# A change to a kernel

A Trainium2 kernel in raw Bass. Each change is traced through the code before it is run; then its result is given, and at the end why.

## The inputs

From the reference program:

~~~python
kernel_name = 'mk_xattn_ffn_d2_seqx_r8_9327f2'
~~~

The reference program's inputs, by name, type and shape:

~~~text
x: float32 [128, 64, 128]
ctx_1024: float32 [128, 64, 128]
L0_xattn_Wq: float32 [128, 128]
L0_xattn_bq: float32 [128]
L0_xattn_Wo: float32 [128, 128]
L0_xattn_bo: float32 [128]
L0_ffn_centroids: float32 [64, 128]
L0_ffn_expert_biases: float32 [64]
L0_ffn_Ws_up: float32 [128, 64]
L0_ffn_Ws_down: float32 [64, 128]
L0_ffn_W_up: float32 [64, 128, 64]
L0_ffn_W_down: float32 [64, 64, 128]
L1_xattn_Wq: float32 [128, 128]
L1_xattn_bq: float32 [128]
L1_xattn_Wk: float32 [128, 128]
L1_xattn_bk: float32 [128]
L1_xattn_Wv: float32 [128, 128]
L1_xattn_bv: float32 [128]
L1_xattn_Wo: float32 [128, 128]
L1_xattn_bo: float32 [128]
L1_ffn_weight: float32 [128, 128]
L1_ffn_ln_gamma: float32 [128]
L1_ffn_ln_beta: float32 [128]
~~~

## The kernel

This version passes the check below. Parts that the changes do not touch are left out, as marked.

~~~python
from contextlib import ExitStack
import numpy as np
import concourse.bass as bass
from concourse import mybir
F32 = mybir.dt.float32
F32R = mybir.dt.float32r
BF16 = mybir.dt.bfloat16
F16 = mybir.dt.float16
I32 = mybir.dt.int32
ALU = mybir.AluOpType
ACT = mybir.ActivationFunctionType
AX = mybir.AxisListType
P = 128
S = 64
D = 128
TILES = 64
H = 16
HD = D // H
E = 64
# ... lines 20 to 27 left out
def at_least(eng, sem, value):
    if isinstance(value, int) and value <= 0:
        return
    eng.wait_ge(sem, value)
# ... lines 32 to 35 left out
def pipeline(eng, count, lag, unroll, step, looped=None):
# ... lines 37 to 39 left out
    looped = count if looped is None else looped
    with eng.Fori(first // unroll, looped // unroll) as g:
        for r in range(unroll):
            step(g * unroll + r, r)
    for t in range(looped, count + lag):
# ... lines 45 to 53 left out
def attention(nc, cst, dram, x, ctxT, x_res, raw, held, norms, routing, shared, sem, n_tiles=TILES):
    peeled = 16
    looped = n_tiles - 16
    pieces = looped // 4 - peeled // 4
    piece = PAIRS * P // pieces
    with ExitStack() as mem:
# ... lines 60 to 64 left out
        mv = sb("a_mv", [P, 2, 2])
        ve = sb("a_ve", [P, 2, 1])
        rstd = sb("a_rstd", [P, 2, 1])
        xn = sb("a_xn", [P, 2, D])
# ... lines 69 to 91 left out
        pj = psum("pj", [P, 4, P])
        pt_in = pj[:, 3, :]
        pj_aff = pj[:, 0:2, :].rearrange("p a (b e) -> p (a b) e", e=E)
# ... lines 95 to 106 left out
        normed = sem("a_normed")
        biased = sem("a_biased")
        turned = sem("a_turned")
# ... lines 110 to 112 left out
        v_out = sem("a_v_out")
# ... lines 114 to 146 left out
        raw_read = sem("a_raw_read")
# ... lines 148 to 151 left out
        first = [(cst["ident"][:], dram["ident"]), (cst["Wq"][:], dram["Wq"]), (cst["bqc"][:], dram["bq"].unsqueeze(1))]
# ... lines 153 to 162 left out
        with nc.Block() as block:
            @block.sync
            def _(sp):
                def step(t, r):
                    if not live(t, 0, n_tiles):
# ... lines 168 to 198 left out
                pipeline(sp, n_tiles, peeled, 4, step, looped)
# ... lines 200 to 206 left out
            def _(dve):
# ... lines 208 to 211 left out
                def aggregate(t, r):
                    wait_apart(dve, stats, 2 * t + 1, idle["dve"])
                    nc.vector.bn_aggr(mv[:, r % 2, :], st[:, r % 2, :]).then_inc(stats, 1)
                def norm(t, r):
                    at_least(dve, rstd_done, 2 * t + 2)
                    at_least(dve, turned, t - 1)
                    nc.vector.tensor_scalar(xn[:, r % 2, :], x_res[:, bass.ds(t, 1), :], mv[:, r % 2, 0:1],
                                            rstd[:, r % 2, :], ALU.subtract, ALU.mult).then_inc(normed, 1)
# ... lines 220 to 231 left out
                def scale_out(t, r):
                    at_least(dve, recip, t + 1)
                    at_least(dve, o_turned, t - 1)
                    nc.vector.tensor_tensor(o[:, r % 2], po[:, :, 0:8], rden[:, r % 2, :].unsqueeze(2).to_broadcast([P, H, HD]),
                                            ALU.mult).then_inc(scaled, 1)
# ... lines 237 to 241 left out
                def route(t, r):
                    if not isinstance(t, int):
                        return
                    if t in late:
                        late[t]()
                    if t == 10:
                        at_least(dve, added, 4)
                        norms.take_stats(x_res, 0)
                    if t == 11:
                        norms.aggregate(dve, 0, idle["dve"])
                    if t == looped + 5:
                        routing.top_of(dve, 0)
                    if t == looped + 6:
                        routing.mark(dve, 0, (0, 1))
                    if t == looped + 7:
                        routing.mark(dve, 0, (2, 3))
                    if t == looped + 8:
                        routing.compare(dve, 0)
                    if looped + 9 <= t < looped + 13:
                        routing.invert(dve, 0, t - (looped + 9))
                    if t == looped + 15:
                        routing.add_up(dve, 0)
                        routing.add_eps(dve, 0)
                        routing.normalise(dve, 0)
                order = ((invert_sum, 6), (scale_out, 6), (shift, 4), (norm, 1), (add_out, 6), (stats_of, 0),
                         (aggregate, 0), (route, 0), (row_max, 3))
                turn = in_order(order, n_tiles)
# ... lines 269 to 276 left out
                def weight_mean():
                    dve.wait_ge(w_summed, 1)
                    nc.vector.tensor_scalar(cst["beta"][:], p_beta, 1.0 / (D * D), None, ALU.mult).then_inc(w_chain, 1)
# ... lines 280 to 284 left out
                def weight_round():
                    dve.wait_ge(w_chain, 4)
                    nc.vector.tensor_scalar(cst["wt"][:], wt_raw, wabs[:], 1.5 * 2 ** 23, ALU.mult, ALU.add).then_inc(w_chain, 1)
# ... lines 288 to 294 left out
                def step(t, r):
# ... lines 296 to 309 left out
                    if isinstance(t, int) and t == n_tiles + 1:
                        at_least(dve, norms.normed, 1)
                        norms.take_stats(x_res, 1)
                    if isinstance(t, int) and t == n_tiles + 2:
# ... lines 314 to 321 left out
                pipeline(dve, n_tiles, peeled, 4, step, looped)
            @block.gpsimd
            def _(pool):
# ... lines 325 to 330 left out
                def expand(t, k):
                    at_least(pool, qk_out, t + 1)
                    at_least(pool, scored, t - 1)
                    nc.gpsimd.tensor_tensor(kx[:, k], qkT[:, k, 1].unsqueeze(2).to_broadcast([P, 2, 4, S]),
                                            cst["hmask"][:].unsqueeze(1).unsqueeze(3).to_broadcast([P, 2, 4, S]),
                                            ALU.mult).then_inc(keys, 1)
                def low_part(t, k):
                    cols = bass.ds((t // 4 - peeled // 4) * piece + (k % 2) * (piece // 2), piece // 2)
                    wait_apart(pool, high, t + k + 1, idle["pool"])
                    nc.gpsimd.tensor_tensor(cst[("wul", "wdl")[k // 2]][:, cols], raw[:, k // 2, cols],
                                            cst[("wuh", "wdh")[k // 2]][:, cols].bitcast(F32), ALU.subtract).then_inc(raw_read, 1)
                def step(t, r):
# ... lines 343 to 348 left out
                    if live(t, 3, n_tiles):
# ... lines 350 to 360 left out
                    if isinstance(t, int) and t == looped + 4:
                        routing.ends(pool, nc.gpsimd, "pool", 0)
                    if isinstance(t, int) and t == looped + 5:
                        routing.fourth_powers(pool, nc.gpsimd, "pool", 0, (0,))
                    if isinstance(t, int) and t == looped + 6:
                        routing.fourth_powers(pool, nc.gpsimd, "pool", 0, (1,))
                    if isinstance(t, int) and t == looped + 7:
                        routing.denominator(pool, nc.gpsimd, "pool", 0)
                    if isinstance(t, int) and t == looped + 8:
                        routing.low_part(pool, 0, 0)
                    if isinstance(t, int) and t == looped + 13:
                        routing.weigh_all(pool, nc.gpsimd, "pool", 0)
                    if isinstance(t, int) and t == looped + 14:
                        routing.weigh_top(pool, nc.gpsimd, "pool", 0)
                    if live(t, 0, n_tiles):
                        at_least(pool, stats, 2 * t + 2)
                        wait_apart(pool, normed, t - 1, idle["pool"])
                        nc.gpsimd.tensor_scalar(ve[:, r % 2, :], mv[:, r % 2, 1:2], 1e-5, None, ALU.add).then_inc(rstd_done, 1)
                        at_least(pool, rstd_done, 2 * t + 1)
                        nc.gpsimd.tensor_tensor(rstd[:, r % 2, :], ve[:, r % 2, :], cst["mhalf"][:], ALU.pow).then_inc(rstd_done, 1)
                    if live(t, 5, n_tiles):
                        at_least(pool, normed, t - 4)
                        nc.gpsimd.tensor_tensor(x_res[:, bass.ds(t - 5, 1), :], x_res[:, bass.ds(t - 5, 1), :],
                                                cst["boe"][:].unsqueeze(1), ALU.add).then_inc(biased, 1)
                    if isinstance(t, int) and t == looped + 16:
                        routing.gates_of(pool, nc.gpsimd, "pool", 0)
                def part(level):
                    return cst["ident"][0:3, level:level + 1]
                def bias_high():
                    pool.wait_ge(tables_landed, 16 * len(tables))
                    pool.wait_ge(o_bias_out, 1)
                    nc.gpsimd.tensor_scalar(braw[:, 0:2, :], braw[:, 0:2, :], float(S), None, ALU.mult).then_inc(parts, 1)
                    pool.wait_ge(parts, 1)
# ... lines 394 to 399 stand in the diff
                def bias_middle():
                    pool.wait_ge(parts, 4)
                    nc.gpsimd.tensor_copy(bpart[:], braw).then_inc(parts, 1)
                    pool.wait_ge(parts, 5)
                    nc.gpsimd.tensor_tensor(braw, braw, bpart[:], ALU.subtract).then_inc(parts, 1)
                def bias_add():
                    pool.wait_ge(parts, 6)
                    nc.gpsimd.tensor_scalar(bpart[:], bpart[:], part(1), None, ALU.mult).then_inc(parts, 1)
                def bias_add_on():
                    pool.wait_ge(parts, 7)
                    nc.gpsimd.tensor_tensor(cst["bias3"][0:3], cst["bias3"][0:3], bpart[:], ALU.add).then_inc(parts, 1)
                def bias_low():
                    pool.wait_ge(parts, 8)
                    nc.gpsimd.tensor_scalar(bpart[:], braw, part(2), None, ALU.mult).then_inc(parts, 1)
# ... lines 414 to 416 left out
                bias_parts = {looped: bias_high, looped + 1: bias_rest, looped + 2: bias_first, looped + 3: bias_middle,
                              looped + 9: bias_add, looped + 10: bias_add_on, looped + 11: bias_low, looped + 12: bias_low_on}
                pipeline(pool, n_tiles, peeled, 4, step, looped)
# ... lines 420 to 422 left out
            def _(act):
                with nc.allow_non_contiguous_dma("biases by column, 128 words each"):
                    for dst, src in first:
                        act.dma_start(dst, src).then_inc(first_landed, 16)
                    act.wait_ge(preset_dve, 1)
                    nc.scalar.activation(warm[:], cst["mhalf"][:], ACT.Exp)
                    for dst, src in second:
                        act.dma_start(dst, src).then_inc(second_landed, 16)
                act.wait_ge(first_landed, 16 * len(first))
                def probs_out(t, r):
                    at_least(act, p_turned, 2 * t + 1)
                    at_least(act, weighed, t - 1)
                    nc.scalar.copy(pT[:, r % 2, 0:4], ppT[:, 0:4, :]).then_inc(p_out, 1)
# ... lines 436 to 451 stand in the diff
                    nc.scalar.copy(oT[:, r % 2], po_turned).then_inc(o_out, 1)
                def qk_copy(t, r):
                    at_least(act, projected, t + 1)
                    at_least(act, scored, t - 1)
                    nc.scalar.activation(qkT[:, r % 2].rearrange("p i b q -> p i (b q)"), pj[:, 0:2, :], ACT.Identity,
                                         bias=cst["bqc"][:]).then_inc(qk_out, 1)
                def v_copy(t, r):
                    if isinstance(t, int) and t == 0:
                        act.wait_ge(preset, 3)
                    at_least(act, weighed, t - 3)
                    for b in range(2):
                        for d in range(2):
                            ins = nc.scalar.copy(vx[64 * d:64 * d + 64, r % 4, :, b, d, 0:8],
                                                 pj[64 * b:64 * b + 64, 2, :].rearrange("p (a c d) -> p a c d", c=2, d=8)[:, :, d, :])
                    ins.then_inc(v_out, 1)
                def exponent(t, r):
                    at_least(act, shifted, t + 1)
                    nc.scalar.activation(prob[:, r % 2], prob[:, r % 2], ACT.Exp).then_inc(exped, 1)
                act.sem_inc(high, peeled)
                def high_part(t, k):
                    if isinstance(t, int):
                        return
                    if k == 0:
# ... lines 475 to 481 stand in the diff
                    turn(t, r)
                    if isinstance(t, int) and t == n_tiles + 2:
                        routing.gates_copy(act, pj, 0)
                    if isinstance(t, int) and t == n_tiles + 4:
                        act.wait_ge(preset_dve, 1)
                        nc.scalar.activation(warm[:], cst["mhalf"][:], ACT.Silu)
                pipeline(act, n_tiles, peeled, 4, step, looped)
            @block.tensor
            def _(pe):
                def scores(t, r):
                    at_least(pe, shifted, t)
                    at_least(pe, keys, t + 1)
                    if isinstance(t, int) and t == 0:
                        pe.wait_ge(masked, 1)
                    if isinstance(t, int) and t == 2:
                        pe.wait_ge(w_chain, 1)
                        nc.tensor.matmul(p_beta, cst["ones"][:], wabs[:], start=True, stop=True).then_inc(w_summed, 1)
                    for half in range(2):
                        for b in range(2):
                            for g in range(4):
                                rows = slice(32 * g, 32 * g + 32)
                                nc.tensor.matmul(ps[64 * b:64 * b + 64, g, :, 32 * half:32 * half + 32],
                                                 cst["maskq"][rows, half, 64 * b:64 * b + 64], cst["maskk"][rows],
                                                 start=(half == 0), stop=False)
                    for g in range(4):
                        rows = slice(32 * g, 32 * g + 32)
                        for b in range(2):
# ... lines 509 to 518 stand in the diff
                def turn_probs_on(t, r):
                    at_least(pe, p_out, 2 * t)
                    for j in range(4, 8):
                        ins = nc.tensor.transpose(ppT[:, j, :], prob[:, r % 2, 2 * j:2 * j + 2].rearrange("p a k -> p (a k)"),
                                                  cst["ident"][:])
                    ins.then_inc(p_turned, 1)
# ... lines 525 to 538 stand in the diff
                    at_least(pe, turned_out, t + 1)
                    at_least(pe, loaded[r % 4], (t // 4) * 32 + 32 if isinstance(t, int) else (t - r % 4) * 8 + 32)
                    if isinstance(t, int) and looped <= t < looped + 3:
                        pe.wait_ge((routing.half_out, routing.turned_out, routing.aff_out)[t - looped], 1)
                    nc.tensor.matmul(pj[:, 0:2, :], cst["Wq"][:], xcT[:, r % 4], start=True, stop=True)
                    nc.tensor.matmul(pj[:, 2, :], xcT[:, r % 4, 1, :], cst["Wq"][:], start=True, stop=True).then_inc(projected, 1)
                def weigh(t, r):
                    if isinstance(t, int) and t == n_tiles - 2:
                        pe.wait_ge(shifted, n_tiles)
                        pe.wait_ge(raw_read, looped - peeled)
                        pe.wait_ge(routing.x_low, 1)
                        up_ahead(nc, cst, routing, shared, range(0, 2))
                    if isinstance(t, int) and t == n_tiles - 1:
                        up_ahead(nc, cst, routing, shared, range(4, 6))
                    at_least(pe, p_out, 2 * t + 2)
                    at_least(pe, v_out, t + 1)
# ... lines 555 to 560 left out
                def out_project(t, r):
                    if isinstance(t, int) and t == n_tiles - 2:
                        up_ahead(nc, cst, routing, shared, range(2, 4))
                    if isinstance(t, int) and t == n_tiles - 1:
# ... lines 565 to 567 left out
                    if isinstance(t, int) and t == n_tiles - 1:
                        up_ahead(nc, cst, routing, shared, range(11, 12))
                order = ((weigh, 6), (turn_probs, 5), (turn_in, 2), (turn_probs_on, 5), (turn_o, 6), (project, 2),
                         (out_project, 6), (scores, 3))
                turn = in_order(order, n_tiles)
                def step(t, r):
# ... lines 574 to 582 left out
                        nc.tensor.matmul(p_bias, bv1col[:].to_broadcast([P, 3]), cst["w1T"][:, 3, :], start=True, stop=False)
                        nc.tensor.matmul(p_bias, cst["ones"][0:1, 0:3], bo1row[:], start=False, stop=True).then_inc(o_bias_made, 1)
                    if isinstance(t, int) and t == 6:
                        pe.wait_ge(o_bias_out, 1)
                    turn(t, r)
                    if isinstance(t, int) and t == 2:
                        pe.wait_ge(third_landed, 16 * len(third))
                        pe.wait_ge(broadcast, 1)
                        nc.tensor.matmul(ppT[:, 0, :], bqB[:], cst["Wo"][:], start=True, stop=False)
                        nc.tensor.matmul(ppT[:, 0, :], cst["ones"][0:1, :], borow[:], start=False, stop=True)
                        nc.tensor.transpose(ppT[:, 1, 0:E], cent[:], cst["ident"][0:E, 0:E]).then_inc(bias_made, 1)
                    if isinstance(t, int) and t == 3:
                        pe.wait_ge(weights_landed, 16 * len(late_weights))
# ... lines 596 to 604 stand in the diff
        self.nc = nc
        sb = lambda name, shape: mem.enter_context(nc.sbuf_tensor(name, shape, F32))
        self.st = sb("r_st", [P, 4, 6])
        self.mv = sb("r_mv", [P, 4, 2])
        self.ve = sb("r_ve", [P, 4])
        self.rstd = sb("r_rstd", [P, 4])
        self.xc = sb("r_xc", [P, 4, D])
        self.xn = sb("r_xn", [P, 4, D])
        self.stats = sem("r_stats")
        self.rstd_done = sem("r_rstd")
        self.centred = sem("r_centred")
        self.normed = sem("r_normed")
    def take_stats(self, x_res, c):
# ... lines 618 to 620 left out
    def aggregate(self, dve, c, idle):
        wait_apart(dve, self.stats, 2 * c + 1, idle)
        for j in range(4):
            ins = self.nc.vector.bn_aggr(self.mv[:, j, :], self.st[:, j, :])
# ... lines 625 to 629 left out
    def roots(self, pool, half, c, idle):
        ops = self.nc.gpsimd
        wait_apart(pool, self.stats, 2 * c + 2, idle)
        ops.tensor_scalar(self.ve[:], self.mv[:, :, 1], 1e-5, None, ALU.add).then_inc(self.rstd_done, 1)
        wait_apart(pool, self.rstd_done, 2 * c + 1, idle)
        ops.tensor_tensor(self.rstd[:], self.ve[:], half[:].to_broadcast([P, 4]), ALU.pow).then_inc(self.rstd_done, 1)
    def centre(self, x_res, c):
        ops = self.nc.gpsimd
        ops.tensor_tensor(self.xc[:], x_res[:, bass.ds(c * 4, 4), :], self.mv[:, :, 0:1].to_broadcast([P, 4, D]),
                          ALU.subtract).then_inc(self.centred, 1)
    def scale(self, pool, c, idle):
# ... lines 641 to 643 left out
        ops.tensor_tensor(self.xn[:], self.xc[:], self.rstd[:].unsqueeze(2).to_broadcast([P, 4, D]), ALU.mult).then_inc(self.normed, 1)
class Routing:
    SPREAD = 4
    def __init__(self, nc, mem, sem, cst, raw, norms):
        self.nc, self.cst, self.norms = nc, cst, norms
# ... lines 649 to 680 left out
        self.turned = sem("r_turned")
        self.half_out = sem("r_half_out")
        self.turned_out = sem("r_turned_out")
        self.x_low = sem("r_x_low")
        self.affine = sem("r_affine")
        self.aff_out = sem("r_aff_out")
        self.biased_done = sem("r_biased_done")
        self.top = sem("r_top")
        self.marked = sem("r_marked")
        self.compared = sem("r_compared")
        self.powers = sem("r_powers")
        self.summed = sem("r_summed")
        self.inverted = sem("r_inverted")
# ... lines 694 to 699 stand in the diff
        self.stored = sem("r_stored")
        self.spread = [sem(f"r_spread{k}") for k in range(self.SPREAD)]
        self.idle = {e: sem(f"r_idle_{e}") for e in ("dve", "act", "pool", "sp", "pe")}
    def turn_in(self, pe, pt, c):
        at_least(pe, self.norms.normed, c + 1)
        at_least(pe, self.g_out, c)
        for j in range(4):
            ins = self.nc.tensor.transpose(pt[:, j, :], self.norms.xn[:, j, :], self.cst["ident"][:])
        ins.then_inc(self.turned, 1)
# ... lines 709 to 717 stand in the diff
    def await_turned(self, eng, c):
        wait_apart(eng, self.turned, c + 1, self.idle["pool"])
    def turned_copy(self, act, pt, c):
        at_least(act, self.turned, c + 1)
        self.nc.scalar.copy(self.xs, pt[:])
    def high_part(self, act, pt, b):
        self.nc.scalar.copy(self.xh[:, b, :], pt[:].rearrange("p j t -> p (j t)")).then_inc(self.turned_out, 1)
    def low_part(self, pool, c, b):
        wait_apart(pool, self.turned_out, c + 1, self.idle["pool"])
        self.nc.gpsimd.tensor_tensor(self.xl[:, b, :], self.xs.rearrange("p j t -> p (j t)"), self.xh[:, b, :].bitcast(F32),
                                     ALU.subtract).then_inc(self.x_low, 1)
    def affinities(self, pe, pt_aff, c):
        at_least(pe, self.turned_out, c + 1)
        for j in range(4):
            ins = self.nc.tensor.matmul(pt_aff[:, j, :], self.xs[:, j, :], self.cst["centT"][:], start=True, stop=True)
        ins.then_inc(self.affine, 1)
    def affinities_out(self, act, pt_aff, c):
        at_least(act, self.affine, c + 1)
        self.nc.scalar.copy(self.aff, pt_aff)
        self.nc.scalar.activation(self.th, pt_aff, ACT.Tanh, scale=0.125).then_inc(self.aff_out, 1)
    def ends(self, eng, ops, name, c):
# ... lines 739 to 742 left out
        ops.tensor_scalar(self.uv[:, 1], self.th, -1.0, 1.0, ALU.mult, ALU.add).then_inc(self.powers, 1)
    def fourth_powers(self, eng, ops, name, c, times=(0, 1)):
        for k in times:
            wait_apart(eng, self.powers, 3 * c + 1 + k, self.idle[name])
            ops.tensor_tensor(self.uv, self.uv, self.uv, ALU.mult).then_inc(self.powers, 1)
# ... lines 748 to 767 left out
        ins = self.nc.vector.reciprocal(self.gate[:, tile, :], self.den[:, tile, :])
# ... lines 769 to 773 left out
    def weigh_all(self, eng, ops, name, c):
        wait_apart(eng, self.inverted, c + 1, self.idle[name])
        ops.tensor_tensor(self.w_all, self.uv[:, 0], self.gate, ALU.mult).then_inc(self.weighed, 1)
    def weigh_top(self, eng, ops, name, c):
        wait_apart(eng, self.compared, c + 1, self.idle[name])
        wait_apart(eng, self.weighed, 2 * c + 1, self.idle[name])
        ops.tensor_tensor(self.w_top, self.w_all, self.chosen, ALU.mult).then_inc(self.weighed, 1)
# ... lines 781 to 786 left out
    def normalise(self, dve, c):
        wait_apart(dve, self.added_up, 2 * c + 2, self.idle["dve"])
        self.nc.vector.reciprocal(self.wrec, self.wsum_e).then_inc(self.normaliser, 1)
    def gates_of(self, eng, ops, name, c):
        wait_apart(eng, self.normaliser, c + 1, self.idle[name])
        ops.tensor_tensor(self.cw, self.w_top, self.wrec.unsqueeze(2).to_broadcast([P, 4, E]), ALU.mult).then_inc(self.gates, 1)
    def turn_gates(self, pe, pt, c):
        wait_apart(pe, self.gates, c + 1, self.idle["pe"])
        wait_apart(pe, self.aff_out, c + 1, self.idle["pe"])
        for j in range(4):
            ins = self.nc.tensor.transpose(pt[0:E, j, :], self.cw[:, j, :], self.cst["ident"][:])
        ins.then_inc(self.g_turned, 1)
    def gates_copy(self, act, pt, c):
        at_least(act, self.g_turned, c + 1)
        at_least(act, self.stored, 16 * c)
        self.nc.scalar.copy(self.cwF, pt[0:E]).then_inc(self.g_out, 1)
# ... lines 803 to 818 left out
def experts(nc, cst, x_res, norms, routing, entry, y_mean, y_rstd, shared, sem, chunks=TILES // 4):
# ... lines 820 to 824 left out
    with ExitStack() as mem:
# ... lines 826 to 837 left out
        py = psum("e_py", [P, 512])
        pt = psum("e_pt", [P, 4, P])
        pt_aff = pt[:, 0:2, :].rearrange("p a (b e) -> p (a b) e", e=E)
# ... lines 841 to 872 left out
        with nc.Block() as block:
            @block.gpsimd
            def _(pool):
# ... lines 876 to 878 left out
                def y_root(c):
                    after(y_stats, 2 * c + 2)
                    nc.gpsimd.tensor_scalar(y_ve[:], y_mv[:, :, 1:2], 1e-5, None, ALU.add).then_inc(y_eps, 1)
                    nc.gpsimd.tensor_tensor(y_mean[:, bass.ds(c * 4, 4)], y_mv[:, :, 0], cst["ones"][:, 0:4],
                                            ALU.mult).then_inc(y_rooted, 1)
# ... lines 884 to 943 left out
            def _(dve):
# ... lines 945 to 948 left out
                def y_add(c):
                    at_least(dve, y_turned, c + 1)
                    nc.vector.tensor_tensor(x_res[:, bass.ds(c * 4, 4), :], x_res[:, bass.ds(c * 4, 4), :], pt[:],
# ... lines 952 to 963 left out
                def step(n, r, chunk):
                    i = r % GROUPS
                    if live(n, 0, turns) and i < FULL:
# ... lines 967 to 971 left out
                        nc.vector.tensor_tensor(flat(m[r % 3][:]), flat(pu[r % 3]), flat(gt[i % SPREAD]), ALU.mult).then_inc(gated, 1)
# ... lines 973 to 981 left out
                    if exists(c + 1):
# ... lines 983 to 996 left out
                        if i == 10:
                            routing.add_up(dve, c + 1)
                            routing.add_eps(dve, c + 1)
                            routing.normalise(dve, c + 1)
# ... lines 1001 to 1017 left out
            def _(act):
# ... lines 1019 to 1021 left out
                def step(n, r, chunk):
# ... lines 1023 to 1045 left out
                    if i == (1 if first else 0):
                        routing.turned_copy(act, pt, c + 1)
                        routing.high_part(act, pt, (r // GROUPS + 1) % 3)
                    if i == 2:
                        routing.affinities_out(act, pt_aff, c + 1)
                    if i == 13:
                        routing.gates_copy(act, pt, c + 1)
# ... lines 1053 to 1057 left out
            def _(pe):
                def turn_out(c):
                    at_least(pe, y_out, c + 1)
                    for j in range(4):
                        ins = nc.tensor.transpose(pt[:, j, :], yT[:, j * P:(j + 1) * P], cst["ident"][:])
# ... lines 1063 to 1082 left out
                def step(n, r, chunk):
# ... lines 1084 to 1097 left out
                    if i == 0 and exists(c + 1):
                        routing.turn_in(pe, pt, c + 1)
                    if i == (3 if first else 1) and exists(c + 1):
                        routing.affinities(pe, pt_aff, c + 1)
# ... lines 1102 to 1104 left out
                    if i == 13 and exists(c + 1):
                        wait_apart(pe, y_added, c, idle["pe"])
                        routing.turn_gates(pe, pt, c + 1)
# ... lines 1108 to 1126 left out
class Entry:
    def __init__(self, nc, held, ctx, sem):
        self.nc, self.ctx = nc, ctx
        self.cin = held[:, 0:1024].rearrange("p (r j d) -> p r j d", r=4, j=2)
        self.xn = held[:, 1024:1536].rearrange("p (r j d) -> p r j d", r=2, j=2)
        self.yT = held[:, 1536:2048]
        self.loaded = [sem(f"n_loaded{r}") for r in range(4)]
        self.normed = sem("n_normed")
    def load(self, sp, n):
        sp.dma_start(self.cin[:, n % 4], self.ctx[2 * n:2 * n + 2].rearrange("a p d -> p a d")).then_inc(self.loaded[n % 4], 16)
    def norm_in(self, x_res, y_mean, y_rstd, n):
        for j in range(2):
            t = 2 * n + j
            ins = self.nc.vector.tensor_scalar(self.xn[:, n % 2, j], x_res[:, t, :], y_mean[:, t:t + 1], y_rstd[:, t:t + 1],
                                               ALU.subtract, ALU.mult)
        ins.then_inc(self.normed, 1)
    def transforms(self, shared, n):
        return shared[:, n % 2].rearrange("p (j i d) -> p j i d", j=2, i=2)
    def transform(self, pe, cst, pf, n):
        pe.wait_ge(self.normed, n + 1)
        pe.wait_ge(self.loaded[n % 4], 16 * (n // 4 + 1))
        for j in range(2):
            for i, src in enumerate((self.xn[:, n % 2, j], self.cin[:, n % 4, j])):
                ins = self.nc.tensor.matmul(pf[:, j, i, :], src, cst["dft"][:, 0:P], start=True, stop=True)
        return ins
def tail(nc, cst, entry, x_res, y_mean, y_rstd, xnT, amax, shared, sem):
    N = TILES // 2
    STEPS = N + 14
    SLOTS = 8
    APART = 8
    DRAINED = N - 10
# ... lines 1158 to 1160 left out
    LAST_GROUP = N // 4 - 1
    CHAIN_STEP = N + 3
    BY_DVE = (0, 2, 4, 6)
    cin, xn = entry.cin, entry.xn
    with ExitStack() as mem:
# ... lines 1166 to 1184 left out
        mv = sb("l_mv", [P, 2, 2, 2])
        ve = sb("l_ve", [P, 2, 2])
        rstd = sb("l_rstd", [P, 2, 2])
        neg = sb("l_neg", [P, 2, 2])
# ... lines 1189 to 1196 left out
        py = psum("l_py", [P, 2, D])
        pt = psum("l_pt", [P, 2, P])
# ... lines 1199 to 1201 left out
        loaded, normed = entry.loaded, entry.normed
# ... lines 1203 to 1229 left out
        ready = sem("l_ready")
# ... lines 1231 to 1238 left out
        def on(s, lag):
            return 0 <= s - lag < N
        def group(s, lag):
            return (s - lag) // 4 if s >= lag and (s - lag) % 4 == 0 and (s - lag) // 4 < N // 4 else None
        def gated(n, i):
            slot, k = n % SLOTS, n % 4
            return nc.gpsimd.tensor_tensor(rr[:, n % 2, i].rearrange("p j (h d) -> p j h d", d=HD),
                                           qkv[:, slot, :, 3, :].rearrange("p j (h d) -> p j h d", d=HD),
                                           cf[:, (n // 4) % 2, i, 2 * k:2 * k + 2, :].unsqueeze(3).to_broadcast([P, 2, H, HD]), ALU.mult)
        with nc.Block() as block:
            @block.sync
            def _(sp):
                for n in range(4, N):
# ... lines 1252 to 1254 left out
            def _(pool):
                for s in range(STEPS):
                    if on(s, 3):
                        n = s - 3
                        pool.wait_ge(q_out, 2 * n + 2)
                        at_least(pool, summed, n - 1)
                        nc.gpsimd.tensor_tensor(pp[:, n % 2], qkv[:, n % SLOTS, :, 1, :].unsqueeze(1).to_broadcast([P, 2, 2, D]),
                                                qkv[:, n % SLOTS, :, 0:4:2, :].rearrange("p j c d -> p c j d"),
                                                ALU.mult).then_inc(products, 1)
                    if on(s, 9):
                        n = s - 9
                        pool.wait_ge(c_out, n // 4 + 1)
                        at_least(pool, inverted, n - 1)
                        gated(n, 0)
                        gated(n, 1).then_inc(mixed, 1)
# ... lines 1270 to 1280 stand in the diff
                        nc.gpsimd.tensor_scalar(y_ve[:], y_mv[:, :, 1], 1e-5, None, ALU.add).then_inc(y_rooted, 1)
                        nc.gpsimd.tensor_tensor(y_mean[:, LAST], y_mv[:, :, 0], cst["ones"][:, 0:4], ALU.mult).then_inc(y_rooted, 1)
                        pool.wait_ge(y_rooted, 2)
                        nc.gpsimd.tensor_tensor(y_rstd[:, LAST], y_ve[:], cst["mhalf"][:].to_broadcast([P, 4]),
                                                ALU.pow).then_inc(y_rooted, 1)
            @block.vector
            def _(dve):
                def top_of(g):
                    dve.wait_ge(correlated, g + 1)
                    for b in range(2):
                        ins = nc.vector.max(out=m8[:, b, :], in_=ext[:, b, :])
                    ins.then_inc(top, 1)
                def shift(g):
# ... lines 1294 to 1305 left out
                def keep(g):
                    dve.wait_ge(chosen, g + 1)
                    dve.wait_ge(exped, g + 1)
                    nc.vector.tensor_tensor(w[:], w[:], e[:], ALU.mult).then_inc(kept, 1)
# ... lines 1310 to 1315 left out
                def scale(g):
                    dve.wait_ge(recip, g + 1)
                    nc.vector.tensor_tensor(w[:], w[:], wrec[:].unsqueeze(2).to_broadcast([P, 2, S]), ALU.mult).then_inc(weights, 1)
# ... lines 1319 to 1322 left out
                def next_in(n):
                    if not 2 <= n < N:
                        return
                    if n == N - 2:
# ... lines 1327 to 1335 left out
                for s in range(STEPS):
# ... lines 1337 to 1344 left out
                    if on(s, 11):
# ... lines 1346 to 1355 left out
                        keep(LAST_GROUP)
                        add_up(LAST_GROUP)
                        invert_sum(LAST_GROUP)
                        scale(LAST_GROUP)
                    if on(s, 11):
                        n = s - 11
                        dve.wait_ge(added, n + 1)
                        at_least(dve, rooted, 2 * n - 2)
                        for j in range(2):
                            ins = nc.vector.bn_stats(st[:, n % 2, j, :], x_res[:, 2 * n + j, :])
                        ins.then_inc(stats, 1)
                        dve.wait_ge(stats, 2 * n + 1)
                        for j in range(2):
# ... lines 1369 to 1376 stand in the diff
                        add_up(g)
                        invert_sum(g)
                        scale(g)
                    if on(s, 4) and s != CHAIN_STEP:
                        sum_up(s - 4)
                    if s - 1 in BY_DVE:
                        n = s - 1
                        dve.wait_ge(transformed, n + 1)
                        at_least(dve, f_out, n)
                        at_least(dve, projected, 2 * (n - 1))
                        nc.vector.tensor_copy(xf[:, n % 2], pf[n % 2]).then_inc(f_out, 1)
                    if s == CHAIN_STEP - 1:
                        sum_up(N - 1)
                    if on(s, 13) and s - 13 < DRAINED:
                        n = s - 13
                        dve.wait_ge(z_turned, n + 1)
                        nc.vector.tensor_scalar(xnT[:, 2 * n * P:2 * (n + 1) * P], pt[:].rearrange("p j t -> p (j t)"),
                                                cst["ln_gamma"][:], cst["ln_beta"][:], ALU.mult, ALU.add).then_inc(z_out, 1)
                        largest(n)
                    if on(s, 14) and s - 14 >= DRAINED:
# ... lines 1397 to 1412 left out
            def _(act):
                for s in range(STEPS):
# ... lines 1415 to 1423 left out
                    if on(s, 1) and s - 1 not in BY_DVE:
# ... lines 1425 to 1429 left out
                    def exponent(k):
                        act.wait_ge(shifted, k + 1)
                        nc.scalar.activation(e[:], e[:], ACT.Exp).then_inc(exped, 1)
                    def factors_out():
                        act.wait_ge(c_transformed, g + 1)
                        at_least(act, mixed, 4 * (g - 1))
                        nc.scalar.copy(cf[:, g % 2].rearrange("p i t h -> p i (t h)"), pab).then_inc(c_out, 1)
                    k = group(s, 8)
                    if k is not None and k != LAST_GROUP:
                        exponent(k)
                    if s == CHAIN_STEP:
                        exponent(LAST_GROUP)
                    if on(s, 10):
                        n = s - 10
                        act.wait_ge(inverted, n + 1)
                        at_least(act, o_projected, n - 1)
# ... lines 1446 to 1464 stand in the diff
                        at_least(act, products, n - SLOTS + 1)
                        for tiles in ((0, 1), (1, 2)) if n < APART else ((0, 2),):
                            some = slice(*tiles)
                            act.wait_ge(projected, 2 * n + tiles[1])
                            nc.scalar.copy(qkv[:, n % SLOTS, some, 1:4, :], pq[:, some])
                            nc.scalar.copy(qkv[S:, n % SLOTS, some, 0, :], pq[0:S, some, 1, :])
                            nc.scalar.copy(qkv[0:S, n % SLOTS, some, 0, :], pq[S:, some, 1, :]).then_inc(q_out, tiles[1] - tiles[0])
            @block.tensor
            def _(pe):
                def correlate(k):
                    pe.wait_ge(summed, 4 * (k + 1))
                    at_least(pe, c_out, k)
                    at_least(pe, chosen, k)
# ... lines 1478 to 1483 left out
                def turn_weights(g):
                    pe.wait_ge(weights, g + 1)
                    at_least(pe, w_out, g)
                    nc.tensor.transpose(pw, w[:].rearrange("p b d -> p (b d)"), cst["ident"][:]).then_inc(w_turned, 1)
# ... lines 1488 to 1493 left out
                def stay_busy(count):
                    for _ in range(count):
                        nc.tensor.matmul(pf[0][:, 0, 0, :], cst["ident"][:], cst["ident"][:], start=True, stop=True)
                for s in range(STEPS):
                    if on(s, 11):
# ... lines 1499 to 1514 left out
                    if on(s, 1):
# ... lines 1516 to 1521 left out
                    if s == 1:
                        for j in range(4):
                            ins = nc.tensor.transpose(pd[:, j, :], entry.yT[:, j * P:(j + 1) * P], cst["ident"][:])
                        ins.then_inc(y_turned, 1)
                    if on(s, 10):
# ... lines 1527 to 1536 left out
                    if on(s, 13):
# ... lines 1538 to 1541 left out
                        for j in range(2):
                            ins = nc.tensor.transpose(pt[:, j, :], zn[:, n % 2, j, :], cst["ident"][:])
# ... lines 1544 to 1546 left out
                    if on(s, 2):
# ... lines 1548 to 1559 left out
def ternary(nc, cst, x_res, xnT, amax, out, shared, sem):
    CHUNKS = TILES // 4
    BY_DVE = (0, 1, 5, 9, 13)
    with ExitStack() as mem:
# ... lines 1564 to 1571 left out
        py = [shared[:, i].rearrange("p (j d) -> p j d", j=4) for i in range(4)]
# ... lines 1573 to 1582 left out
        with nc.Block() as block:
            @block.vector
            def _(dve):
                nc.vector.tensor_reduce(gcol[:], amax[:], AX.X, ALU.max).then_inc(chain, 1)
                dve.wait_ge(chain, 1)
                nc.vector.tensor_scalar(diag[:], cst["ident"][:], gcol[:], None, ALU.mult).then_inc(chain, 1)
# ... lines 1589 to 1592 left out
                nc.vector.tensor_scalar(bound[:, 0:1], gall[:], edge, None, ALU.mult)
                nc.vector.tensor_scalar(bound[:, 1:2], gall[:], -edge, None, ALU.mult).then_inc(chain, 1)
# ... lines 1595 to 1601 left out
                def add_rows(c, first, last, product):
                    nc.vector.scalar_tensor_tensor(res[:, c, first:last].rearrange("p j d -> p (j d)"),
                                                   product.rearrange("p j d -> p (j d)"), cst["beta"][:],
                                                   x_res[:, 4 * c + first:4 * c + last, :].rearrange("p j d -> p (j d)"),
                                                   ALU.mult, ALU.add).then_inc(summed, 1)
# ... lines 1607 to 1621 left out
            def _(pe):
                def stay_busy(count):
                    for _ in range(count):
                        nc.tensor.matmul(py[3][:, 0, :], cst["ident"][:], cst["ident"][:], start=True, stop=True)
# ... lines 1626 to 1661 left out
def host_tables():
    r = np.arange(S)
    return {
        "ident": np.eye(P, dtype=np.float32),
# ... lines 1666 to 1671 left out
def two_layers(nc, d, out):
    with ExitStack() as mem:
        def sb(name, shape, dt=F32):
            return mem.enter_context(nc.sbuf_tensor(name, shape, dt))
        def sem(name):
            return mem.enter_context(nc.semaphore(name))
        shapes = {
            "ident": ([P, P], F32), "hmask": ([P, 4], F32), "maskq": ([P, 2, P], BF16),
# ... lines 1680 to 1686 left out
        cst = {name: sb(name, shape, dt) for name, (shape, dt) in shapes.items()}
# ... lines 1688 to 1707 left out
        ternary(nc, cst, x_res, xnT2, amax, out.rearrange(rows, p=2), shared, sem)
# ... lines 1709 to 1735 left out
~~~

## The check

Each version is built for the chip and then run in the instruction-level simulator with its race detector on. The run must end, and the outputs must be finite and agree with the reference within bounds. A version can fail by a data race, a semaphore race, a deadlock, NaN or inf, wrong values, a read of memory that it has not written, or a refusal by the build. The simulator fills memory that was never written with NaN and refuses most reads of bytes that still belong to an earlier tile.

## Change 1, to the kernel above

~~~diff
--- before.py
+++ after.py
@@ -394,6 +394,7 @@
                     nc.gpsimd.tensor_copy(bpart[:], braw).then_inc(parts, 1)
                 def bias_rest():
                     pool.wait_ge(parts, 2)
+                    pool.wait_ge(normed, looped + 1)
                     nc.gpsimd.tensor_tensor(braw, braw, bpart[:], ALU.subtract).then_inc(parts, 1)
                 def bias_first():
                     nc.gpsimd.tensor_scalar(cst["bias3"][0:3], bpart[:], part(0), None, ALU.mult).then_inc(parts, 1)
@@ -436,16 +437,17 @@
                 def probs_out_on(t, r):
                     at_least(act, p_turned, 2 * t + 2)
                     nc.scalar.copy(pT[:, r % 2, 4:8], ppT[:, 4:8, :]).then_inc(p_out, 1)
+                def routed_copy(t, r):
+                    if isinstance(t, int) and t == looped:
+                        act.wait_ge(raw_read, looped - peeled)
+                    if isinstance(t, int) and looped <= t < looped + 2:
+                        routing.pair_out(act, pj, t - looped)
+                    if isinstance(t, int) and t == looped + 2:
+                        routing.affinities_out(act, pj_aff, 0)
                 def turned_copy(t, r):
                     at_least(act, turned, t + 1)
                     at_least(act, projected, t - 3)
                     nc.scalar.copy(xcT[:, r % 4, 0, :], pt_in).then_inc(turned_out, 1)
-                    if isinstance(t, int) and t == looped:
-                        act.wait_ge(raw_read, looped - peeled)
-                    if isinstance(t, int) and looped <= t < looped + 2:
-                        routing.pair_out(pj, t - looped)
-                    if isinstance(t, int) and t == looped + 2:
-                        routing.affinities_out(act, pj_aff, 0)
                 def o_copy(t, r):
                     at_least(act, o_turned, t + 1)
                     at_least(act, wo_done, t - 1)
@@ -475,7 +477,7 @@
                         at_least(act, raw_landed, 16 * 10)
                     cols = bass.ds(((t - k) // 4 - peeled // 4) * piece + (k % 2) * (piece // 2), piece // 2)
                     nc.scalar.copy(cst[("wuh", "wdh")[k // 2]][:, cols], raw[:, k // 2, cols]).then_inc(high, 1)
-                order = ((high_part, 0), (turned_copy, 2), (probs_out, 5), (o_copy, 6), (probs_out_on, 5), (exponent, 4), (qk_copy, 2),
+                order = ((high_part, 0), (routed_copy, 2), (turned_copy, 2), (probs_out, 5), (o_copy, 6), (probs_out_on, 5), (exponent, 4), (qk_copy, 2),
                          (v_copy, 2))
                 turn = in_order(order, n_tiles)
                 def step(t, r):
@@ -509,10 +511,19 @@
                             ins = nc.tensor.matmul(ps[64 * b:64 * b + 64, g], qkT[rows, r % 2, 0, b], kx[rows, r % 2, b],
                                                    start=False, stop=True)
                     ins.then_inc(scored, 1)
+                def route(t):
+                    if isinstance(t, int) and looped <= t < looped + 2:
+                        pe.wait_ge(v_out, t)
+                        routing.turn_pair(pj, t - looped)
+                    if isinstance(t, int) and t == looped + 2:
+                        pe.wait_ge(v_out, t)
+                        routing.affinities(pe, pj_aff, 0)
                 def turn_probs(t, r):
                     at_least(pe, exped, t + 1)
                     at_least(pe, p_out, 2 * t - 1)
                     for j in range(4):
+                        if j == 2:
+                            route(t + 3)
                         ins = nc.tensor.transpose(ppT[:, j, :], prob[:, r % 2, 2 * j:2 * j + 2].rearrange("p a k -> p (a k)"),
                                                   cst["ident"][:])
                     ins.then_inc(p_turned, 1)
@@ -525,14 +536,13 @@
                 def turn_in(t, r):
                     at_least(pe, normed, t + 1)
                     at_least(pe, v_out, t)
-                    if isinstance(t, int) and looped <= t < looped + 2:
-                        routing.turn_pair(pj, t - looped)
-                    if isinstance(t, int) and t == looped + 2:
-                        routing.affinities(pe, pj_aff, 0)
                     nc.tensor.transpose(pt_in, xn[:, r % 2, :], cst["ident"][:]).then_inc(turned, 1)
                 def turn_o(t, r):
                     if isinstance(t, int) and t == n_tiles - 1:
                         up_ahead(nc, cst, routing, shared, range(6, 9))
+                    if isinstance(t, int) and t == n_tiles - 4:
+                        pe.wait_ge(v_out, n_tiles)
+                        routing.turn_gates(pe, pj, 0)
                     at_least(pe, scaled, t + 1)
                     nc.tensor.transpose(po_turned, o[:, r % 2].rearrange("p h d -> p (h d)"), cst["ident"][:]).then_inc(o_turned, 1)
                 def project(t, r):
@@ -596,9 +606,6 @@
                         for k in range(4):
                             ins = nc.tensor.transpose(ppT[:, 4 + k, :], w1[:, k, :], cst["ident"][:])
                         ins.then_inc(w_turned, 1)
-                    if isinstance(t, int) and t == n_tiles + 2:
-                        pe.wait_ge(v_out, n_tiles)
-                        routing.turn_gates(pe, pj, 0)
                 pipeline(pe, n_tiles, peeled, 4, step, looped)
 class ChunkNorm:
     def __init__(self, nc, mem, sem):
@@ -694,6 +701,7 @@
         self.weighed = sem("r_weighed")
         self.added_up = sem("r_added_up")
         self.normaliser = sem("r_normaliser")
+        self.pair_turned = sem("r_pair_turned")
         self.gates = sem("r_gates")
         self.g_turned = sem("r_g_turned")
         self.g_out = sem("r_g_out")
@@ -709,9 +717,9 @@
     def turn_pair(self, pt, k):
         for j in range(2):
             ins = self.nc.tensor.transpose(pt[:, j, :], self.norms.xn[:, 2 * k + j, :], self.cst["ident"][:])
-        if k == 1:
-            ins.then_inc(self.turned, 1)
-    def pair_out(self, pt, k):
+        ins.then_inc((self.pair_turned, self.turned)[k], 1)
+    def pair_out(self, act, pt, k):
+        act.wait_ge((self.pair_turned, self.turned)[k], 1)
         self.nc.scalar.copy(self.xs[:, 2 * k:2 * k + 2, :], pt[:, 0:2, :])
         ins = self.nc.scalar.copy(self.xh[:, 0, 256 * k:256 * k + 256], pt[:, 0:2, :].rearrange("p j t -> p (j t)"))
         ins.then_inc((self.half_out, self.turned_out)[k], 1)
@@ -1270,11 +1278,12 @@
                     lag = 11 if s < CHAIN_STEP else 12
                     if on(s, lag) and s != CHAIN_STEP:
                         n = s - lag
-                        pool.wait_ge(ready, n + 1)
+                        pool.wait_ge(ready, 2 * n + 1)
                         at_least(pool, z_normed, n - 1)
                         nc.gpsimd.tensor_tensor(rstd[:, n % 2], ve[:, n % 2], cst["mhalf"][:].to_broadcast([P, 2]),
                                                 ALU.pow).then_inc(rooted, 1)
                         pool.wait_ge(rooted, 2 * n + 1)
+                        pool.wait_ge(ready, 2 * n + 2)
                         nc.gpsimd.tensor_tensor(offset[:, n % 2], neg[:, n % 2], rstd[:, n % 2], ALU.mult).then_inc(rooted, 1)
                     if s == 6:
                         pool.wait_ge(y_stats, 2)
@@ -1369,8 +1378,8 @@
                             ins = nc.vector.bn_aggr(mv[:, n % 2, j, :], st[:, n % 2, j, :])
                         ins.then_inc(stats, 1)
                         dve.wait_ge(stats, 2 * n + 2)
-                        nc.vector.tensor_scalar(neg[:, n % 2], mv[:, n % 2, :, 0], -1.0, None, ALU.mult)
                         nc.vector.tensor_scalar(ve[:, n % 2], mv[:, n % 2, :, 1], 1e-3, None, ALU.add).then_inc(ready, 1)
+                        nc.vector.tensor_scalar(neg[:, n % 2], mv[:, n % 2, :, 0], -1.0, None, ALU.mult).then_inc(ready, 1)
                     if g is not None:
                         choose(g)
                         keep(g)
@@ -1446,19 +1455,25 @@
                         nc.scalar.copy(oT[:, n % 2], po[:]).then_inc(o_out, 1)
                     if g is not None:
                         factors_out()
-                    if on(s, 12):
-                        n = s - 12
+                    def normalise(n):
                         act.wait_ge(rooted, 2 * n + 2)
                         at_least(act, z_turned, n - 1)
                         for j in range(2):
                             ins = nc.scalar.activation(zn[:, n % 2, j, :], x_res[:, 2 * n + j, :], ACT.Identity,
                                                        bias=offset[:, n % 2, j:j + 1], scale=rstd[:, n % 2, j:j + 1])
                         ins.then_inc(z_normed, 1)
-                    if on(s, 13) and s - 13 >= DRAINED:
-                        n = s - 13
+                    def stretch(n):
                         act.wait_ge(z_turned, n + 1)
                         nc.scalar.activation(xnT[:, 2 * n * P:2 * (n + 1) * P], pt[:], ACT.Identity,
                                              bias=cst["ln_beta"][:], scale=cst["ln_gamma"][:]).then_inc(z_out, 1)
+                    if on(s, 12) and s - 12 == N - 1:
+                        stretch(N - 2)
+                        normalise(N - 1)
+                    else:
+                        if on(s, 12):
+                            normalise(s - 12)
+                        if on(s, 13) and s - 13 >= DRAINED:
+                            stretch(s - 13)
                     if on(s, 2):
                         n = s - 2
                         at_least(act, mixed, n - SLOTS + 1)
~~~

### Trace

1. The hunks, in order:
   - Pool `bias_rest` gains a wait on `normed`, value looped + 1 = 49.
   - ACT: the routing reads of `pj` leave `turned_copy` for a new `routed_copy`, which now precedes it. `pair_out` takes `act`.
   - PE: `route(t)` is new and called from `turn_probs` with t + 3. `turn_in` loses the routing transposes and affinities.
   - PE: `turn_gates` goes from step n_tiles + 2 into `turn_o` at t = n_tiles - 4.
   - `Routing`: new semaphore `pair_turned`; `pair_out` now waits on it or on `turned`.
   - Tail: `ready` rises twice per n, with `neg` after `ve`; Pool has two waits.
   - Tail ACT: `normalise` and `stretch` are swapped at one step.

2. Sizes and indices. n_tiles = 64, peeled = 16, looped = 48. Steps T = 48 onward are unrolled with integers. `pj` is `[P, 4, P]` in fp32: 4 * 128 * 4 = 2048 bytes per partition, which is exactly one PSUM bank. So `pj[:, 0:2, :]`, `pj_aff` and `pt_in = pj[:, 3, :]` all share that bank, on all four quadrants.

3. Does `bias_rest` deadlock? It is keyed at T = 49 and waits for `normed` 49, which is DVE `norm(48)` at T = 49. That needs `rstd_done` 98, which Pool issued at T = 48, and `turned` 47 from `turn_in(46)` at PE T = 48. DVE's earlier work at T = 49, `scale_out(43)` and `shift(45)`, depends on `weigh(43)` and `scores(45)`, and `scores(45)` needs `expand(45)` from Pool T = 48. Nothing there asks Pool for a T = 49 instruction. It can be met.

4. Does `route` hit the right tile? At T = 50 `turn_probs` has t = 45, so `route(48)` runs `turn_pair(pj, 0)`. At T = 51 it is `route(49)`, at T = 52 `route(50)`, which issues `affinities`. These are the same steps as formerly in `turn_in` (lag 2). Inside the Fori t is not an int, so nothing is emitted.

5. Is `pj[:, 0:2]` free at `route(48)`? `pe.wait_ge(v_out, t)` with 48 means `v_copy(47)` finished. `qk_copy(47)` precedes it on ACT, a strict FIFO. So the last readers of tile 47 are through, and the writes of `turn_pair` are ordered after them.

6. Is the source `norms.xn` ready, now that the wait on `normed` 49 no longer precedes the transposes? Its statistics are taken at DVE T = 10 and 11; the step issuing `scale` is in left-out lines. The printed code does not settle its place.

7. Does `pair_out` wait for a PE step that itself waits for ACT? ACT T = 50 waits for `pair_turned` 1. PE reaches it after `weigh(44)` (`p_out` 90, ACT T = 49), `exped` 46 (ACT T = 49), `p_out` 89 and `v_out` 48 (both ACT T = 49). The wait on `raw_read` 32 needs Pool work through T = 47. No cycle.

8. What does PE do while `pair_out(48)` reads? After `turn_pair`, whose second transpose raises `pair_turned`, PE issues transposes j = 2, 3 into `ppT`, a separate tensor, and then `turn_in(48)`:
   - `at_least(pe, normed, t + 1)`: 49, raised by DVE `norm(48)`, issued at step 49;
   - `at_least(pe, v_out, t)`: 48, already met in `route`;
   - `nc.tensor.transpose(pt_in, ...)`: a write to `pj[:, 3, :]`.

   On ACT, the `pair_turned` wait releases two copies out of `pj[:, 0:2, :]`, and only the second raises `half_out`.

9. Does anything order that transpose after the copies? `half_out` is awaited only in `project(48)`, later on PE than `turn_in(48)`. `norm(48)` waits on `rstd_done` and `turned`, neither coming from `pair_out`. `v_out` 48 precedes `pair_out`. So there is no chain from the copies to the transpose. In the other direction, `pair_out` no longer waits for `turned` of tile 48: `turned_copy(48)`, which does, now comes after it on ACT. Nothing orders either before the other.

10. Was it ordered before the change? PE issued `turn_pair`, then `turn_in`, whose `turned` increment released `turned_copy`, and only then `pair_out` read. PE's next `pj` write, `project`, waited for `half_out`. The bank therefore had one user at a time, and moving the reads ahead of `turned_copy` removed that order.

11. Do the disjoint columns matter? The Trainium skill's PSUM page says a TensorE write and a ScalarE read in the same bank and quadrant collide even at disjoint columns, and must be guarded by bank, not address. The columns do not excuse it.

12. Do the other two trips repeat it? At T = 51, `pair_out(49)` is released by `turned` 1 of Routing, and `turn_in(49)` needs only `normed` 50 and `v_out` 49. At T = 52, `affinities_out` reads `pj_aff` after `affine`, while `turn_in(50)` writes `pt_in`; the wait on `aff_out` comes in `project(50)`. Three occurrences of the same gap.

13. `turn_gates` now sits in `turn_o(60)`, T = 66. `v_out` 64 comes from ACT T = 65; `gates` from Pool T = 64. ACT's `gates_copy` at T = 66 waits for `g_turned`, and `turn_in` is past its last tile. This move closes.

14. Tail `ready`: after `ve` of n it is 2n + 1, after `neg` 2n + 2. Pool's pow reads `ve` after 2n + 1, and the multiply reads `neg` after 2n + 2. DVE is the only printed incrementer, and the counts match.

15. Tail ACT at s = 43 (N = 32): `stretch(30)` needs `z_turned` 31, PE's transpose of n = 30 at s = 43, which rests on `normalise(30)` from s = 42. `normalise(31)` follows. At s = 44 only `stretch(31)` remains. No item is lost or doubled, and there is no cycle.

16. Weighing: deadlock and count suspicions in the printed lines close. The fault found is in steps 8 to 12: ACT reading `pj[:, 0:2]` with PE transposing into `pj[:, 3]` of the same bank, ordered by no semaphore. Since no wait separates them, a race detector that includes bank conflicts should meet it first at tile 48. The remaining doubt is whether disjoint columns of one bank are flagged. The forecast is a data race.

Verdict before the run: it fails with a data race (chance of passing: 14 in 100).

### Result

The version failed with a data race.

~~~text
PsumBankConflict: PSUM bank conflict (core 0): Activation READ(pj) and the earlier PE WRITE(pj) both use PSUM bank 4, partitions 0-31, and nothing orders them: the earlier instruction is PE instruction #2466 and engine Activation is only synchronized with PE instructions through #2463.
Prior Instruction I-3998 :  PE Matmult wait:S[a_v_out]>=48 out=[dt.float32@pj_set+384:[[512, 128], [1, 128]]] in=[dt.float32@ident_set:[[128, 128], [1, 128]], dt.float32@a_xn_set:[[256, 128], [1, 128]]] start_tensor_calc=True stop_tensor_calc=True is_transpose=True tile_size=(128, 128) tile_position=(0, 0)  update:S[a_turned]++1
Current Instruction I-2315 : ACT TensorCopy wait:S[r_pair_turned]>=1 out=[dt.float32@raw_set:[[8448, 128], [1, 256]]] in=[dt.float32@pj_set:[[512, 128], [1, 256]]] 
~~~

## Trying a fix

Steps 8 to 12 found this. PE #2466 is turn_in(48), writing pj+384 after a_v_out 48. The ACT read is pair_out's first copy, synchronized only through #2463 by r_pair_turned. turn_in must wait for half_out, turned_out and aff_out at tiles 48, 49 and 50.

~~~diff
--- before.py
+++ after.py
@@ -537,4 +537,6 @@
                     at_least(pe, normed, t + 1)
                     at_least(pe, v_out, t)
+                    if isinstance(t, int) and looped <= t < looped + 3:
+                        pe.wait_ge((routing.half_out, routing.turned_out, routing.aff_out)[t - looped], 1)
                     nc.tensor.transpose(pt_in, xn[:, r % 2, :], cst["ident"][:]).then_inc(turned, 1)
                 def turn_o(t, r):
~~~

Each awaited increment sits on the last routing copy of its trip, so pj has one user when turn_in writes it. routed_copy precedes turned_copy on ACT and needs only the earlier PE route, so no cycle arises. The early route, pair_turned and the ACT order stay. The later waits in project become redundant. Remaining risk: norms.xn readiness, the aliases of braw, or a tail hazard resting on left-out lines that the first fault hid. Chance of passing: 85 in 100.

The patched version passed the check.

The pass confirms that the patch cures the fault, at tiles 48, 49 and 50 together; no trip was tested alone, nor was it run on a chip. It gives up the overlap of three `pt_in` transposes with the routing copies. "must wait" is too strong: copying after `turned` would also order them. "needs only the earlier PE route" omits `act.wait_ge(raw_read, looped - peeled)`.

## Why change 1 failed

The deciding rule is on the Trainium skill's PSUM page: one bank and quadrant admits one engine at a time, whatever the columns. Before the change, the `turned` wait held ACT's reads behind the transpose. On a chip the result would be spoiled if the two overlap: that page measures `PSUM_COLLISION` and wrong read data for a TensorE write against a ScalarE read. This kernel on a chip is not run.

The trace in hindsight. The forecast was right, and steps 8 to 10 decided it. Step 16's doubt, whether disjoint columns are flagged, is settled: they are. Step 12's further occurrences at tiles 49 and 50 were not seen to fail, since the check stopped at the first; the patched version orders them too. Step 6 left the placing of the `norms.xn` producer to left-out lines, and step 3 leans on left-out DVE lines; the passing run met no fault at either. The patched version leaves the moves of steps 13 to 15 as the change made them, and they passed with it.

To carry over. When a read of a PSUM tile is given an earlier semaphore or moved ahead of another wait on its queue, check every access by another engine to the same bank and quadrant, disjoint columns included, for an order with that read. The order may run either way: the access waits for the read, or the read waits for the access.
